# A change to a kernel

A Trainium2 kernel in Tile for eight cores. Each change is traced through the code before it is run; then its result is given, and at the end why.

## The inputs

From the reference program:

~~~python
kernel_name = 'mk_macaron_d1_jaxref_r8_a60bdd'
~~~

The reference program's inputs, by name, type and shape, before any split over the cores:

~~~text
L0_attn_x: bfloat16 [1, 2048, 128]
L0_attn_wq: bfloat16 [128, 128]
L0_attn_w_down: bfloat16 [128, 64]
L0_attn_wk_up: bfloat16 [64, 128]
L0_attn_wv_up: bfloat16 [64, 128]
L0_attn_wo: bfloat16 [128, 128]
L0_ffn_in_proj_w: bfloat16 [384, 128]
L0_ffn_in_proj_b: bfloat16 [384]
L0_ffn_out_proj_w: bfloat16 [128, 128]
L0_ffn_out_proj_b: bfloat16 [128]
L0_ffn_ln1_g: bfloat16 [128]
L0_ffn_ln1_b: bfloat16 [128]
L0_ffn_ln2_g: bfloat16 [128]
L0_ffn_ln2_b: bfloat16 [128]
L0_ffn_wg: bfloat16 [128, 8]
L0_ffn_w1: bfloat16 [8, 128, 512]
L0_ffn_b1: bfloat16 [8, 512]
L0_ffn_w2: bfloat16 [8, 512, 128]
L0_ffn_b2: bfloat16 [8, 128]
~~~

## The kernel

This version passes the check below. Lines that stand in the diff are not repeated here, as marked.

~~~python
import numpy as np
import ml_dtypes
import concourse.bass as bass
from concourse import mybir
from contextlib import ExitStack
BF = mybir.dt.bfloat16
F32 = mybir.dt.float32
U32 = mybir.dt.uint32
ALU = mybir.AluOpType
AF = mybir.ActivationFunctionType
ALL = [list(range(8))]
CORES = ("core_a", "core_b", "hbm")
SCALE = float(1.0 / np.sqrt(np.float32(8.0)))
def input_shard_spec():
    return {
        "L0_ffn_w1": (CORES, None, None),
        "L0_ffn_w2": (CORES, None, None),
        "L0_ffn_b1": (CORES, None),
        "L0_ffn_b2": (CORES, None),
    }
def _shared_table():
# ... lines 22 to 49 stand in the diff
    I = {k.replace("L0_ffn_", "").replace("L0_attn_", "a_"): v for k, v in ins.items()}
    out = outs[0]
    bf = ml_dtypes.bfloat16
    shared_d = nc.inline_tensor(_shared_table().astype(bf), name="shared_tab")
    core_d = nc.inline_tensor(_core_table().astype(bf), name="core_tab")
    with ExitStack() as es:
        wp = es.enter_context(tc.sbuf_pool(name="wp", bufs=1))
        sp = es.enter_context(tc.sbuf_pool(name="sp", bufs=2))
        pp = es.enter_context(tc.sbuf_pool(name="pp", bufs=6))
        psS = es.enter_context(tc.psum_pool(name="psS", bufs=3))
        psA = es.enter_context(tc.psum_pool(name="psA", bufs=1))
        psM = es.enter_context(tc.psum_pool(name="psM", bufs=1))
        def W(shape, dt=BF, name=None):
            return wp.tile(shape, dt, name=name)
        def M(dt=F32, wide=True):
            n = 512 if dt == F32 else 1024
# ... lines 66 to 113 stand in the diff
        mhalf = W([128, 1], F32, "mhalf")
        nc.vector.memset(mhalf[:], -0.5)
        ones = W([128, 128], BF, "ones")
        nc.vector.memset(ones[:], 1.0)
        onesH = W([128, 4, 32], BF, "onesH")
        nc.vector.memset(onesH[:], 0.0)
        for hh in range(4):
            nc.vector.memset(onesH[:, hh, 8 * hh : 8 * hh + 8], 1.0)
        ident32 = W([128, 128], F32, "ident32")
# ... lines 123 to 128 stand in the diff
        Kall = [W([128, 8, 128], BF, f"K{a}") for a in range(2)]
        Vall = [W([128, 8, 128], BF, f"V{a}") for a in range(2)]
        Fall = [W([64, 8, 2, 128], BF, f"F{a}") for a in range(2)]
        nc.vector.memset(b12all[:], 0.0)
        for f in range(2):
            for a in range(2):
                nc.vector.memset(Call[f][a][:], 0.0)
        shared_outs = [W12all, b12all, *Call[0], *Call[1], *Kall, *Vall, *Fall]
        cc = es.enter_context(
# ... lines 138 to 154 stand in the diff
        nc.vector.tensor_copy(owT[:], owT_p[:, 0:128])
        wf_p = M()
        nc.tensor.matmul(wf_p[:, 0:128], wv_s[:], owT[:], start=True, stop=True)
        G = W([128, 128], F32, "G")
        nc.vector.tensor_tensor(G[:], wf_p[:, 0:128], ident32[:], op=ALU.add)
        M1_p = M()
# ... lines 161 to 235 stand in the diff
                if shadow:
                    nc.vector.tensor_copy(o, i)
                else:
                    nc.scalar.copy(o, i)
            xT_p = m(BF if idn is ident else F32)
# ... lines 241 to 247 stand in the diff
            z = m()
# ... lines 249 to 255 stand in the diff
            nT_p = m()
            nc.tensor.transpose(nT_p[:, 0:128], n1[:], ident32[:])
# ... lines 258 to 264 stand in the diff
            mx = sp.tile([128, 8], F32, name="mx")
# ... lines 266 to 277 stand in the diff
            y1 = sp.tile([128, 128], F32, name="y1")
            nc.gpsimd.tensor_tensor(y1[:], n1[:], g1b, op=ALU.mult)
# ... lines 280 to 289 stand in the diff
            pm = sp.tile([128, 8, 128], BF, name="pm")
            for h in range(2):
                P = m()
                nc.tensor.matmul(P[:, 0:512], yTb[:], W12all[:, 4 * h : 4 * h + 4, :].rearrange("p e k -> p (e k)"), start=True, stop=False)
                nc.tensor.matmul(P[:, 0:512], ones[:], b12all[:, 4 * h : 4 * h + 4, :].rearrange("p e k -> p (e k)"), start=False, stop=True)
                nc.vector.tensor_tensor(
                    pm[:, 4 * h : 4 * h + 4, :],
                    P[:, 0:512].rearrange("p (e k) -> p e k", e=4),
                    oh[:, 4 * h : 4 * h + 4].unsqueeze(2).to_broadcast([128, 4, 128]),
                    op=ALU.mult,
                )
                yield
            osel_p = m()
            for e in range(8):
                nc.tensor.matmul(osel_p[:, 0:128], ident, pm[:, e, :], start=e == 0, stop=e == 7)
            if shadow:
                osel = sp.tile([128, 128], F32, name="osel")
                nc.vector.tensor_copy(osel[:], osel_p[:, 0:128])
                osel = osel[:]
            else:
# ... lines 310 to 319 stand in the diff
            gk = sp.tile([128, 1], F32, name="gk")
            nc.vector.tensor_tensor(gk[:], keep[:], gate[:], op=ALU.mult)
# ... lines 322 to 328 stand in the diff
            yield
# ... lines 330 to 336 stand in the diff
            m3, r3 = stats(x1[a][:], "3", shadow)
            xn = sp.tile([128, 128], BF, name="xn")
            nc.vector.tensor_scalar(xn[:], x1[a][:], m3, r3, op0=ALU.subtract, op1=ALU.mult)
            xT_p = m(BF)
            nc.tensor.transpose(xT_p[:, 0:128], xn[:], ident)
            xnT = sp.tile([128, 128], BF, name="xnT")
            nc.vector.tensor_copy(xnT[:], xT_p[:, 0:128])
            yield
            qk_p = m()
            for w in range(4):
                nc.tensor.matmul(qk_p[:, w * 128 : w * 128 + 128], wqk[:, w, :], xnT[:], start=True, stop=True)
            cs_ = ct[:, a * 256 : a * 256 + 256]
            abk = sp.tile([128, 256], F32, name="abk")
            nc.vector.tensor_tensor(abk[:], qk_p[:, 0:256], cs_, op=ALU.mult)
            kx = sp.tile([128, 128], BF, name="kx")
            nc.vector.tensor_tensor(kx[:], abk[:, 0:128], abk[:, 128:256], op=ALU.add)
# ... lines 353 to 360 stand in the diff
            nc.tensor.matmul(v_p[:, 0:128], xnT[:], wvv[:], start=True, stop=True)
            v = sp.tile([128, 128], BF, name="v")
            if shadow:
                nc.vector.tensor_copy(v[:], v_p[:, 0:128])
# ... lines 365 to 383 stand in the diff
            blocks = [(b, j, h) for b in range(a + 1) for j in range(4) for h in range(2)]
            units = []
            two = []
            for blk in blocks:
# ... lines 388 to 429 stand in the diff
                    where[(blk, g)] = P[:, q // per, (q % per) * n : (q % per) * n + n]
            def pv(blk):
                b, j, h = blk
                j0 = j if b == a else 0
                for which in range(2):
# ... lines 435 to 441 stand in the diff
                                src,
                                start=not started and which == 0 and hh == 0,
                                stop=blk == blocks[-1] and which == 1 and hh == 3,
                                skip_group_check=True,
                            )
                started.append(blk)
            lag = 3
            for n in range(len(units) + lag):
                if n < len(units):
                    qk(units[n])
                if n >= lag:
                    for blk in units[n - lag][3]:
                        pv(blk)
                fill()
            R = sp.tile([128, 128], F32, name="R")
            nc.vector.reciprocal(R[:], acc[:, 1, :])
            On = sp.tile([128, 128], BF, name="On")
            nc.vector.tensor_tensor(
                On[:].rearrange("p (i j two) -> p j i two", j=4, two=2),
                acc[:, 0, :].rearrange("p (j i two) -> p j i two", j=4, two=2),
                R[:].rearrange("p (j i two) -> p j i two", j=4, two=2),
# ... lines 463 to 474 stand in the diff
        def chain(*gens):
            for g in gens:
                yield from g
        def zipped(g0, g1, lead):
            n = 0
            for _ in g0:
# ... lines 481 to 494 stand in the diff
~~~

## The check

Each version is built for the chip and then run in the instruction-level simulator with its race detector on. The run must end, and the outputs must be finite and agree with the reference within bounds. A version can fail by a data race, a semaphore race, a deadlock, NaN or inf, wrong values, a read of memory that it has not written, or a refusal by the build. The simulator fills memory that was never written with NaN and refuses most reads of bytes that still belong to an earlier tile. Tile gives a tile its slot at its first write; tiles of one tag take their slots in the order in which the code first writes them, while other ready work may be reordered; a deadlock over slots is found when the kernel is built.

## Change 1, to the kernel above

~~~diff
--- before.py
+++ after.py
@@ -22,28 +22,32 @@
     p = np.arange(128)
     ident = np.eye(128)
     center = np.eye(128) - 1.0 / 128
-    j = p // 2 % 4
-    before = ((j[:, None] == j[None]) & (p[:, None] < p[None])).astype(float)
-    page = (j[:, None] == np.arange(4)[None]).astype(float)
-    head = ((p[:, None] // 8) % 4 == np.arange(4)[None]).astype(float)
+    both = []
+    for j in (p % 4, p // 2 % 4):
+        both.append(((j[:, None] == j[None]) & (p[:, None] < p[None])).astype(float))
+        both.append((j[:, None] == np.arange(4)[None]).astype(float))
+    perm = np.zeros((128, 128))
+    perm[p, p // 8 * 8 + p % 4 * 2 + p // 4 % 2] = 1
+    head = (p[:, None] // 8 % 8 == np.arange(8)[None]).astype(float)
     iota = np.tile(np.arange(8.0), (128, 1))
-    return np.concatenate([ident, center, before, page, head, iota], 1).astype(np.float32)
+    return np.concatenate([ident, center, both[0], both[2], perm, both[1], both[3], head, iota], 1).astype(np.float32)
 def _core_table():
     p = np.arange(128)
     inv = 1.0 / 10000.0 ** (np.arange(0, 8, 2, dtype=np.float32) / 8)
     freq = inv[(p % 8) // 2]
-    out = np.zeros((8, 128, 768), np.float32)
+    out = np.zeros((8, 128, 896), np.float32)
     for c in range(8):
         for a in range(2):
-            tok = ((4 * a + p // 2 % 4) * 256 + 32 * c + p // 8 * 2 + p % 2).astype(np.float32)
+            tok = ((4 * a + p % 4) * 256 + 32 * c + p // 4).astype(np.float32)
             ang = (tok[None] * freq[:, None]).astype(np.float32)
             out[c, :, a * 256 : a * 256 + 128] = np.cos(ang)
             out[c, :, a * 256 + 128 : a * 256 + 256] = np.sin(ang)
         out[c, 0, 512:640] = np.where(p // 16 > c, -30000.0, 0.0)
-        jj = p // 2 % 4
-        for r in range(8):
-            for j in range(4):
-                out[c, r * 4 + j, 640:768] = (j < jj) | ((j == jj) & (r < c))
+        out[c, 64, 512:640] = out[c, 0, 512:640]
+        for f, jj in enumerate((p % 4, p // 2 % 4)):
+            for r in range(8):
+                for j in range(4):
+                    out[c, r * 4 + j, 640 + 128 * f : 768 + 128 * f] = (j < jj) | ((j == jj) & (r < c))
     return out
 def kernel(tc, ins, outs):
     nc = tc.nc
@@ -66,48 +70,48 @@
             if wide:
                 return psS.tile([128, 2 * n], dt, name="S", tag="S")
             return psM.tile([128, n], dt, name="m", tag="m")
+        sh = W([128, 664], BF, "sh")
+        nc.scalar.dma_start(out=sh[:], in_=shared_d[:, :])
+        ident, center, perm = sh[:, 0:128], sh[:, 128:256], sh[:, 512:640]
+        before = sh[:, 256:384], sh[:, 384:512]
+        page = sh[:, 640:644], sh[:, 644:648]
+        head, iota = sh[:, 648:656], sh[:, 656:664]
+        wv_s, ow_s = W([128, 128], BF, "wv_s"), W([128, 128], BF, "ow_s")
+        nc.scalar.dma_start(out=ow_s[:], in_=I["out_proj_w"][:, :])
+        nc.scalar.dma_start(out=wv_s[:], in_=I["in_proj_w"][256:384, :])
+        w1_s, w2_s = W([128, 512], BF, "w1_s"), W([128, 4, 128], BF, "w2_s")
+        nc.scalar.dma_start(out=w1_s[:], in_=I["w1"][0])
+        nc.scalar.dma_start(out=w2_s[:], in_=I["w2"][0].rearrange("(f p) k -> p f k", p=128))
         nc.scalar.preload_act_table_set("natural_log_exp_and_others")
-        sh = W([128, 400], BF, "sh")
-        nc.sync.dma_start(out=sh[:], in_=shared_d[:, :])
-        ident, center, before = sh[:, 0:128], sh[:, 128:256], sh[:, 256:384]
-        page, head, iota = sh[:, 384:388], sh[:, 388:392], sh[:, 392:400]
-        wv_s, ow_s = W([128, 128], BF, "wv_s"), W([128, 128], BF, "ow_s")
-        nc.sync.dma_start(out=ow_s[:], in_=I["out_proj_w"][:, :])
-        nc.sync.dma_start(out=wv_s[:], in_=I["in_proj_w"][256:384, :])
         pid = nc.sync.partition_id()
-        xv = I["a_x"][0].rearrange("(a j r i two) d -> r a two i j d", a=2, r=8, i=16, two=2)
+        xv = I["a_x"][0].rearrange("(a j r i) d -> r a i j d", a=2, r=8, i=32)
         x_in = []
         for a in range(2):
             t = W([128, 128], BF, f"x{a}")
-            for two in range(2):
-                half = t[:].rearrange("(n two) d -> two n d", two=2)[two]
-                nc.sync.dma_start(out=half, in_=xv[bass.ds(pid, 1), a, two])
+            nc.sync.dma_start(out=t[:], in_=xv[bass.ds(pid, 1), a])
             x_in.append(t)
-        ct = W([128, 768], BF, "ct")
+        ct = W([128, 896], BF, "ct")
         nc.sync.dma_start(out=ct[:], in_=core_d[bass.ds(pid, 1)].rearrange("o p f -> (o p) f"))
-        maskK, prior = ct[:, 512:640], ct[:, 640:768]
-        rows = W([128, 128], BF, "rows")
-        nc.gpsimd.memset(rows[:], 0.0)
-        nc.gpsimd.dma_start(out=rows[4:5, :], in_=I["in_proj_b"][256:384].unsqueeze(0))
-        nc.gpsimd.dma_start(out=rows[9:10, :], in_=I["out_proj_b"][:].unsqueeze(0))
-        nc.gpsimd.dma_start(out=rows[5:6, :], in_=I["ln1_g"][:].unsqueeze(0))
-        nc.gpsimd.dma_start(out=rows[6:7, :], in_=I["ln1_b"][:].unsqueeze(0))
-        nc.gpsimd.dma_start(out=rows[0:4, :], in_=I["b1"][0].rearrange("(f p) -> f p", p=128))
-        nc.gpsimd.dma_start(out=rows[7:8, :], in_=I["ln2_g"][:].unsqueeze(0))
-        nc.gpsimd.dma_start(out=rows[8:9, :], in_=I["ln2_b"][:].unsqueeze(0))
-        w1_s, w2_s = W([128, 512], BF, "w1_s"), W([128, 4, 128], BF, "w2_s")
-        nc.scalar.dma_start(out=w1_s[:], in_=I["w1"][0])
-        nc.scalar.dma_start(out=w2_s[:], in_=I["w2"][0].rearrange("(f p) k -> p f k", p=128))
+        maskK, prior = ct[:, 512:640], (ct[:, 640:768], ct[:, 768:896])
+        rowsA, rowsB = W([128, 128], BF, "rowsA"), W([128, 128], BF, "rowsB")
+        nc.vector.memset(rowsA[:], 0.0)
+        nc.vector.memset(rowsB[:], 0.0)
+        nc.gpsimd.dma_start(out=rowsA[0:1, :], in_=I["in_proj_b"][256:384].unsqueeze(0))
+        nc.gpsimd.dma_start(out=rowsA[1:2, :], in_=I["out_proj_b"][:].unsqueeze(0))
+        nc.gpsimd.dma_start(out=rowsA[2:3, :], in_=I["ln1_g"][:].unsqueeze(0))
+        nc.gpsimd.dma_start(out=rowsA[3:4, :], in_=I["ln1_b"][:].unsqueeze(0))
+        nc.gpsimd.dma_start(out=rowsB[0:4, :], in_=I["b1"][0].rearrange("(f p) -> f p", p=128))
+        nc.gpsimd.dma_start(out=rowsB[4:5, :], in_=I["b2"][:, :])
+        nc.gpsimd.dma_start(out=rowsB[5:6, :], in_=I["ln2_g"][:].unsqueeze(0))
+        nc.gpsimd.dma_start(out=rowsB[6:7, :], in_=I["ln2_b"][:].unsqueeze(0))
         wg_s = W([128, 8], BF, "wg_s")
-        nc.scalar.dma_start(out=wg_s[:], in_=I["wg"][:, :])
+        nc.sync.dma_start(out=wg_s[:], in_=I["wg"][:, :])
         wq_s, wd_s = W([128, 128], BF, "wq_s"), W([128, 64], BF, "wd_s")
         wkv_s, wo_s = W([64, 2, 128], BF, "wkv_s"), W([128, 128], BF, "wo_s")
-        nc.scalar.dma_start(out=wd_s[:], in_=I["a_w_down"][:, :])
-        nc.scalar.dma_start(out=wkv_s[:, 0, :], in_=I["a_wk_up"][:, :])
-        nc.scalar.dma_start(out=wkv_s[:, 1, :], in_=I["a_wv_up"][:, :])
+        nc.sync.dma_start(out=wd_s[:], in_=I["a_w_down"][:, :])
+        nc.sync.dma_start(out=wkv_s[:, 0, :], in_=I["a_wk_up"][:, :])
+        nc.sync.dma_start(out=wkv_s[:, 1, :], in_=I["a_wv_up"][:, :])
         nc.sync.dma_start(out=wq_s[:], in_=I["a_wq"][:, :])
-        b2row = W([1, 128], BF, "b2row")
-        nc.sync.dma_start(out=b2row[:], in_=I["b2"][:, :])
         nc.sync.dma_start(out=wo_s[:], in_=I["a_wo"][:, :])
         eps = W([128, 1], F32, "eps")
         nc.vector.memset(eps[:], 1e-5)
@@ -123,6 +127,9 @@
         nc.vector.tensor_copy(ident32[:], ident)
         center32 = W([128, 128], F32, "center32")
         nc.vector.tensor_copy(center32[:], center)
+        perm32 = W([128, 128], F32, "perm32")
+        iota32 = W([128, 8], U32, "iota32")
+        nc.vector.tensor_copy(iota32[:], iota)
         W12all = W([128, 8, 128], BF, "W12all")
         b12all = W([128, 8, 128], BF, "b12all")
         Call = [[W([128, 8], BF, f"C{f}{a}") for a in range(2)] for f in range(2)]
@@ -138,17 +145,16 @@
             tc.collective(replica_groups=ALL, shared_outs=[t[:] for t in shared_outs], sems=12)
         )
         sem_of = {id(t): cc.sems[n] for n, t in enumerate(shared_outs)}
-        def gather(dst, src, pattern, part=None, **kw):
+        def gather(dst, src, pattern, to=None, **kw):
             s = sem_of[id(dst)]
-            to = dst[:] if part is None else dst[0:part]
-            inc = cc.remote_dma_broadcast_einops(to, src, remote_sem=s, repeat=pattern, **kw)
+            inc = 0
+            for t, f in zip(to or [dst[:]], src if isinstance(src, list) else [src]):
+                inc += cc.remote_dma_broadcast_einops(t, f, remote_sem=s, repeat=pattern, **kw)
             cc.wait_inc(s, inc, acquire=[dst[:]])
-        Qf = [W([128, 4, 4, 128], BF, f"Qf{a}") for a in range(2)]
+        Qf = [W([128, 2, 4, 128], BF, f"Qf{a}") for a in range(2)]
         Vp = [W([128, 8, 4, 4, 32], BF, f"Vp{a}") for a in range(2)]
-        for a in range(2):
-            nc.gpsimd.memset(Qf[a][:], 0.0)
-        for a in range(2):
-            nc.gpsimd.memset(Vp[a][:], 0.0)
+        nc.vector.memset(Vp[0][:], 0.0)
+        nc.gpsimd.memset(Vp[1][:].rearrange("p x g h c -> p (x g h c)").bitcast(F32), 0.0)
         owT_p = M(BF)
         nc.tensor.transpose(owT_p[:, 0:128], ow_s[:], ident)
         owT = W([128, 128], BF, "owT")
@@ -161,75 +167,86 @@
         nc.tensor.matmul(M1_p[:, 0:128], center32[:], G[:], start=True, stop=True)
         M1 = W([128, 128], F32, "M1")
         nc.vector.tensor_copy(M1[:], M1_p[:, 0:128])
-        rows_p = M(BF)
-        nc.tensor.transpose(rows_p[:, 0:128], rows[:], ident)
-        cols = W([128, 10], F32, "cols")
-        nc.vector.tensor_copy(cols[:], rows_p[:, 0:10])
-        colsb = W([128, 10], BF, "colsb")
-        nc.vector.tensor_copy(colsb[:], rows_p[:, 0:10])
-        g1c, b1c = cols[:, 5:6], cols[:, 6:7]
+        rowsA_p = M(BF)
+        nc.tensor.transpose(rowsA_p[:, 0:128], rowsA[:], ident)
+        cols = W([128, 4], F32, "cols")
+        nc.vector.tensor_copy(cols[:], rowsA_p[:, 0:4])
+        bvb = W([128, 1], BF, "bvb")
+        nc.vector.tensor_copy(bvb[:], rowsA_p[:, 0:1])
+        g1c, b1c = cols[:, 2:3], cols[:, 3:4]
+        def row(rows, n):
+            return ident[:, n : n + 1].to_broadcast([128, 128]), rows[:]
         bias_p = M()
-        nc.tensor.matmul(bias_p[:, 0:128], colsb[:, 4:5].to_broadcast([128, 128]), owT[:], start=True, stop=False)
-        nc.tensor.matmul(bias_p[:, 0:128], ident[:, 9:10].to_broadcast([128, 128]), rows[:], start=False, stop=True)
+        nc.tensor.matmul(bias_p[:, 0:128], bvb[:].to_broadcast([128, 128]), owT[:], start=True, stop=False)
+        nc.tensor.matmul(bias_p[:, 0:128], *row(rowsA, 1), start=False, stop=True)
         biasbc = W([128, 128], F32, "biasbc")
         nc.scalar.copy(biasbc[:], bias_p[:, 0:128])
         wg32 = W([128, 8], F32, "wg32")
-        nc.gpsimd.tensor_copy(wg32[:], wg_s[:])
-        w1T_p = M(BF)
-        for f in range(4):
-            nc.tensor.transpose(w1T_p[:, f * 128 : f * 128 + 128], w1_s[:, f * 128 : f * 128 + 128], ident)
-        w1T = W([128, 512], BF, "w1T")
-        nc.scalar.copy(w1T[:], w1T_p[:, 0:512])
-        w12_p = M()
-        for f in range(4):
-            nc.tensor.matmul(w12_p[:, 0:128], w1T[:, f * 128 : f * 128 + 128], w2_s[:, f, :], start=f == 0, stop=f == 3)
-        w12 = W([128, 128], BF, "w12")
-        nc.scalar.copy(w12[:], w12_p[:, 0:128])
-        gather(W12all, w12[:], "R p f -> S p R f")
-        b12_p = M()
-        for f in range(4):
-            nc.tensor.matmul(b12_p[0:1, 0:128], colsb[:, f : f + 1], w2_s[:, f, :], start=f == 0, stop=f == 3)
-        b12 = W([1, 128], BF, "b12")
-        nc.vector.tensor_tensor(b12[:], b12_p[0:1, 0:128], b2row[:], op=ALU.add)
-        gather(b12all, b12[:], "R p f -> S p R f", part=1)
-        rep_p = M()
-        for n, src in enumerate((5, 6, 7, 8)):
-            nc.tensor.matmul(
-                rep_p[:, n * 128 : n * 128 + 128], ident[:, src : src + 1].to_broadcast([128, 128]), rows[:], start=True, stop=True
-            )
+        w12, b12 = W([128, 128], BF, "w12"), W([1, 128], BF, "b12")
         rep = W([128, 4, 128], F32, "rep")
-        nc.scalar.copy(rep[:, 0:2, :].rearrange("p a b -> p (a b)"), rep_p[:, 0:256])
-        nc.scalar.mul(rep[:, 2:4, :].rearrange("p a b -> p (a b)"), rep_p[:, 256:512], 0.5)
         g1b, b1b, g2h, b2h = (rep[:, n, :] for n in range(4))
         wqk = W([128, 4, 128], BF, "wqk")
-        wdT_p = M(BF)
-        nc.tensor.transpose(wdT_p[0:64, 0:128], wd_s[:], ident)
-        wdT = W([64, 128], BF, "wdT")
-        nc.scalar.copy(wdT[:], wdT_p[0:64, 0:128])
-        wkv_p = M()
-        nc.tensor.matmul(wkv_p[:, 0:256], wdT[:], wkv_s[:].rearrange("p a b -> p (a b)"), start=True, stop=True)
         wvv = W([128, 128], BF, "wvv")
-        nc.scalar.copy(wvv[:], wkv_p[:, 128:256])
-        nc.scalar.copy(wqk[:, 0, :], wkv_p[:, 0:128])
-        nc.gpsimd.tensor_copy(wqk[:, 2, :], wq_s[:])
-        for w in (0, 2):
-            pair = lambda n: wqk[:, n, :].rearrange("p (m two) -> p m two", two=2)
-            nc.gpsimd.tensor_scalar(pair(w + 1)[:, :, 0], pair(w)[:, :, 1], -1.0, None, op0=ALU.mult)
-            nc.gpsimd.tensor_copy(pair(w + 1)[:, :, 1], pair(w)[:, :, 0])
-        def stats(src, nm, shadow):
+        def setup():
+            w1T_p = M(BF)
+            for f in range(4):
+                nc.tensor.transpose(w1T_p[:, f * 128 : f * 128 + 128], w1_s[:, f * 128 : f * 128 + 128], ident)
+            w1T = W([128, 512], BF, "w1T")
+            nc.scalar.copy(w1T[:], w1T_p[:, 0:512])
+            yield
+            w12_p = M()
+            for f in range(4):
+                nc.tensor.matmul(w12_p[:, 0:128], w1T[:, f * 128 : f * 128 + 128], w2_s[:, f, :], start=f == 0, stop=f == 3)
+            nc.scalar.copy(w12[:], w12_p[:, 0:128])
+            gather(W12all, w12[:], "R p f -> S p R f")
+            nc.vector.tensor_copy(wg32[:], wg_s[:])
+            yield
+            colB_p = M(BF)
+            nc.tensor.transpose(colB_p[:, 0:128], rowsB[:], ident)
+            colsb = W([128, 4], BF, "colsb")
+            nc.scalar.copy(colsb[:], colB_p[:, 0:4])
+            b12_p = M()
+            for f in range(4):
+                nc.tensor.matmul(b12_p[0:1, 0:128], colsb[:, f : f + 1], w2_s[:, f, :], start=f == 0, stop=False)
+            nc.tensor.matmul(b12_p[0:1, 0:128], ident[:, 4:5], rowsB[:], start=False, stop=True)
+            nc.scalar.copy(b12[:], b12_p[0:1, 0:128])
+            gather(b12all, b12[:], "R p f -> S p R f", to=[b12all[0:1]])
+            yield
+            rep_p = M()
+            for n, src in enumerate((row(rowsA, 2), row(rowsA, 3), row(rowsB, 5), row(rowsB, 6))):
+                nc.tensor.matmul(rep_p[:, n * 128 : n * 128 + 128], *src, start=True, stop=True)
+            nc.scalar.copy(rep[:, 0:2, :].rearrange("p a b -> p (a b)"), rep_p[:, 0:256])
+            nc.scalar.mul(rep[:, 2:4, :].rearrange("p a b -> p (a b)"), rep_p[:, 256:512], 0.5)
+            yield
+            wdT_p = M(BF)
+            nc.tensor.transpose(wdT_p[0:64, 0:128], wd_s[:], ident)
+            wdT = W([64, 128], BF, "wdT")
+            nc.scalar.copy(wdT[:], wdT_p[0:64, 0:128])
+            wkv_p = M()
+            nc.tensor.matmul(wkv_p[:, 0:256], wdT[:], wkv_s[:].rearrange("p a b -> p (a b)"), start=True, stop=True)
+            nc.scalar.copy(wvv[:], wkv_p[:, 128:256])
+            nc.scalar.copy(wqk[:, 0, :], wkv_p[:, 0:128])
+            nc.scalar.copy(wqk[:, 2, :], wq_s[:])
+            yield
+            for w in (0, 2):
+                pair = lambda n: wqk[:, n, :].rearrange("p (m two) -> p m two", two=2)
+                nc.scalar.mul(pair(w + 1)[:, :, 0], pair(w)[:, :, 1], -1.0)
+                nc.scalar.copy(pair(w + 1)[:, :, 1], pair(w)[:, :, 0])
+            yield
+        def stats(src, nm, pool):
             s6 = sp.tile([128, 6], F32, name="s6")
             nc.vector.bn_stats(s6[:], src)
             mv = sp.tile([128, 2], F32, name="mv" + nm)
             nc.vector.bn_aggr(mv[:], s6[:])
             r = sp.tile([128, 1], F32, name="r" + nm)
-            if shadow:
+            if pool:
                 nc.gpsimd.tensor_tensor(r[:], mv[:, 1:2], eps[:], op=ALU.add)
                 nc.gpsimd.tensor_tensor(r[:], r[:], mhalf[:], op=ALU.pow)
             else:
                 nc.scalar.activation(r[:], mv[:, 1:2], AF.Ln, bias=eps[:])
                 nc.scalar.activation(r[:], r[:], AF.Exp, scale=-0.5)
             return mv[:, 0:1], r[:]
-        def ffn(f, a, xin, idn, dst, shadow):
+        def ffn(f, a, xin, idn, dst, shadow, pool):
             def m(dt=F32):
                 return M(dt, wide=not shadow)
             def copy(o, i):
@@ -241,7 +258,7 @@
             nc.tensor.transpose(xT_p[:, 0:128], xin, idn)
             xT = sp.tile([128, 128], F32, name="xT")
             copy(xT[:], xT_p[:, 0:128])
-            _, r0 = stats(xin, "0", shadow)
+            _, r0 = stats(xin, "0", pool in (1, 3))
             xb = sp.tile([128, 128], F32, name="xb")
             nc.gpsimd.tensor_tensor(xb[:], xin, b2h, op=ALU.add)
             yield
@@ -249,7 +266,7 @@
             nc.tensor.matmul(z[:, 0:128], xT[:], M1[:], start=True, stop=True)
             u = sp.tile([128, 128], F32, name="u")
             nc.vector.scalar_tensor_tensor(u[:], z[:, 0:128], r0, biasbc[:], op0=ALU.mult, op1=ALU.add)
-            m1, r1 = stats(u[:], "1", shadow)
+            m1, r1 = stats(u[:], "1", pool in (1, 3))
             n1 = sp.tile([128, 128], F32, name="n1")
             nc.vector.tensor_scalar(n1[:], u[:], m1, r1, op0=ALU.subtract, op1=ALU.mult)
             yield
@@ -258,7 +275,7 @@
             yT = sp.tile([128, 128], F32, name="yT")
             nc.vector.tensor_scalar(yT[:], nT_p[:, 0:128], g1c, b1c, op0=ALU.mult, op1=ALU.add)
             yTb = sp.tile([128, 128], BF, name="yTb")
-            nc.gpsimd.tensor_copy(yTb[:], yT[:])
+            (nc.vector.tensor_copy if pool in (1, 3) else nc.scalar.copy)(yTb[:], yT[:])
             yield
             lg = m()
             nc.tensor.matmul(lg[:, 0:8], yT[:], wg32[:], start=True, stop=True)
@@ -266,12 +283,10 @@
             nc.vector.max(mx[:], lg[:, 0:8])
             ix = sp.tile([128, 8], U32, name="ix")
             nc.vector.max_index(ix[:], mx[:], lg[:, 0:8])
-            ixf = sp.tile([128, 1], F32, name="ixf")
-            nc.vector.tensor_copy(ixf[:], ix[:, 0:1])
             oh = sp.tile([128, 8], BF, name="oh")
-            nc.vector.tensor_scalar(oh[:], iota, ixf[:], None, op0=ALU.is_equal)
+            nc.vector.tensor_tensor(oh[:], iota32[:], ix[:, 0:1].to_broadcast([128, 8]), op=ALU.is_equal)
             nmx = sp.tile([128, 1], F32, name="nmx")
-            nc.gpsimd.tensor_scalar(nmx[:], mx[:, 0:1], -1.0, None, op0=ALU.mult)
+            nc.vector.tensor_scalar(nmx[:], mx[:, 0:1], -1.0, None, op0=ALU.mult)
             ex = sp.tile([128, 8], F32, name="ex")
             es_ = sp.tile([128, 1], F32, name="es_")
             nc.scalar.activation(ex[:], lg[:, 0:8], AF.Exp, bias=nmx[:], accum_out=es_[:])
@@ -280,10 +295,10 @@
             nc.gpsimd.tensor_tensor(y1[:], y1[:], b1b, op=ALU.add)
             yield
             cnt = m()
-            nc.tensor.matmul(cnt[0:4, 0:8], page, oh[:], start=True, stop=True)
+            nc.tensor.matmul(cnt[0:4, 0:8], page[f], oh[:], start=True, stop=True)
             cs = sp.tile([4, 8], BF, name="cs")
             nc.vector.tensor_copy(cs[:], cnt[0:4, 0:8])
-            gather(Call[f][a], cs[:], "R p f -> S (R p) f", part=32)
+            gather(Call[f][a], cs[:], "R p f -> S (R p) f", to=[Call[f][a][0:32]])
             gate = sp.tile([128, 1], F32, name="gate")
             nc.vector.reciprocal(gate[:], es_[:])
             yield
@@ -310,10 +325,10 @@
                 osel = osel_p[:, 0:128]
             yield
             loc = m()
-            nc.tensor.matmul(loc[:, 0:8], before, oh[:], start=True, stop=False)
+            nc.tensor.matmul(loc[:, 0:8], before[f], oh[:], start=True, stop=False)
             if a == 1:
                 nc.tensor.matmul(loc[:, 0:8], ones[:], Call[f][0][:], start=False, stop=False)
-            nc.tensor.matmul(loc[:, 0:8], prior, Call[f][a][:], start=False, stop=True)
+            nc.tensor.matmul(loc[:, 0:8], prior[f], Call[f][a][:], start=False, stop=True)
             kj = sp.tile([128, 8], F32, name="kj")
             keep = sp.tile([128, 1], F32, name="keep")
             nc.vector.scalar_tensor_tensor(kj[:], loc[:, 0:8], 256.0, oh[:], op0=ALU.is_lt, op1=ALU.mult, accum_out=keep[:])
@@ -322,7 +337,7 @@
             u2 = sp.tile([128, 128], F32, name="u2")
             nc.vector.scalar_tensor_tensor(u2[:], osel, gk[:], y1[:], op0=ALU.mult, op1=ALU.add)
             yield
-            m2, r2 = stats(u2[:], "2", shadow)
+            m2, r2 = stats(u2[:], "2", pool >= 2)
             t = sp.tile([128, 128], F32, name="t")
             nc.vector.scalar_tensor_tensor(t[:], u2[:], m2, g2h, op0=ALU.subtract, op1=ALU.mult)
             nc.vector.scalar_tensor_tensor(dst, t[:], r2, xb[:], op0=ALU.mult, op1=ALU.add)
@@ -330,7 +345,6 @@
         x1 = [W([128, 128], F32, f"x1{a}") for a in range(2)]
         x2 = [W([128, 128], F32, f"x2{a}") for a in range(2)]
         y3 = [W([128, 128], BF, f"y3{a}") for a in range(2)]
-        headb = head
         def qkv(a, shadow):
             def m(dt=F32):
                 return M(dt, wide=not shadow)
@@ -353,8 +367,8 @@
             gather(Kall[a], kx[:], "R p t -> S p R t")
             abq = sp.tile([128, 256], F32, name="abq")
             nc.vector.tensor_tensor(abq[:], qk_p[:, 256:512], cs_, op=ALU.mult)
-            qx = sp.tile([128, 4, 16, 2], BF, name="qx")
-            perm = lambda ap: ap.rearrange("p (i j two) -> p j i two", j=4, two=2)
+            qx = sp.tile([128, 4, 32], BF, name="qx")
+            perm = lambda ap: ap.rearrange("p (i j) -> p j i", j=4)
             nc.vector.tensor_tensor(qx[:], perm(abq[:, 0:128]), perm(abq[:, 128:256]), op=ALU.add)
             yield
             v_p = m()
@@ -365,19 +379,18 @@
             else:
                 nc.scalar.copy(v[:], v_p[:, 0:128])
             gather(Vall[a], v[:], "R (i jh) f -> S (R i) jh f", sizes={"jh": 8, "i": 16})
-            for g in range(4):
-                rs = slice(32 * g, 32 * g + 32)
+            for gl in range(2):
                 nc.vector.tensor_tensor(
-                    Qf[a][rs, g, :, :],
-                    qx[rs].rearrange("p j i two -> p (j i two)").unsqueeze(1).to_broadcast([32, 4, 128]),
-                    headb[rs].unsqueeze(2).to_broadcast([32, 4, 128]),
+                    Qf[a][:, gl, :, :],
+                    qx[:].rearrange("p j i -> p (j i)").unsqueeze(1).to_broadcast([128, 4, 128]),
+                    head[:, 4 * gl : 4 * gl + 4].unsqueeze(2).to_broadcast([128, 4, 128]),
                     op=ALU.mult,
                 )
             yield
             flat = Vp[a][:].rearrange("p x g h c -> p (x g) (h c)")
             vsrc = Vall[a][:].rearrange("p x (g c) -> p (x g) c", g=4)
             for hh in range(4):
-                nc.gpsimd.tensor_copy(flat[:, :, 40 * hh : 40 * hh + 8], vsrc[:, :, 8 * hh : 8 * hh + 8])
+                nc.vector.tensor_copy(flat[:, :, 40 * hh : 40 * hh + 8], vsrc[:, :, 8 * hh : 8 * hh + 8])
             yield
         def attend(a, fill):
             acc = psA.tile([128, 2, 128], F32, name="acc")
@@ -388,42 +401,48 @@
                 b, j, h = blk
                 nj = 4 - j if b == a else 4
                 if nj >= 3:
-                    units.append(([(blk, 0), (blk, 1)], nj * 128, 1, []))
-                    units.append(([(blk, 2), (blk, 3)], nj * 128, 1, [blk]))
+                    units.append(([(blk, 0), (blk, 2)], nj * 128, 1, []))
+                    units.append(([(blk, 1), (blk, 3)], nj * 128, 1, [blk]))
                 elif nj == 2:
-                    units.append(([(blk, g) for g in range(4)], 256, 2, [blk]))
+                    units.append(([(blk, g) for g in (0, 1, 2, 3)], 256, 2, [blk]))
                 else:
                     two.append(blk)
                     if len(two) == 2:
-                        units.append(([(bk, g) for bk in two for g in range(4)], 128, 4, list(two)))
+                        units.append(([(bk, g) for g in range(4) for bk in two], 128, 4, list(two)))
             where = {}
             started = []
             def qk(unit):
                 pieces, n, per, _ = unit
                 S = psS.tile([128, 2, 512], F32, name="S", tag="S")
-                for q, (blk, g) in enumerate(pieces):
-                    b, j, h = blk
-                    j0 = j if b == a else 0
-                    diag = b == a
-                    lhsT = Kall[b][:].rearrange("p r (i x) -> p (r i) x", x=8)[:, :, 2 * j + h]
-                    dst = S[:, q // per, (q % per) * n : (q % per) * n + n]
-                    nc.tensor.matmul(
-                        dst,
-                        lhsT,
-                        Qf[a][:, g, :, 32 * j0 : 128],
-                        start=True,
-                        stop=not diag,
-                        skip_group_check=True,
-                    )
-                    if diag:
-                        nc.tensor.matmul(
-                            dst.rearrange("p (h c) -> p h c", h=4)[:, :, 0:32],
-                            maskK,
-                            ones[:].rearrange("p (h c) -> p h c", h=4),
-                            start=False,
-                            stop=True,
-                            skip_group_check=True,
-                        )
+                half = len(pieces) // 2
+                for step in range(2):
+                    for q0 in range(half):
+                        for q in (q0, q0 + half):
+                            blk, g = pieces[q]
+                            b, j, h = blk
+                            diag = b == a
+                            if step and not diag:
+                                continue
+                            rows = slice(0, 64) if g < 2 else slice(64, 128)
+                            dst = S[:, q // per, (q % per) * n : (q % per) * n + n]
+                            if step == 0:
+                                nc.tensor.matmul(
+                                    dst,
+                                    Kall[b][rows].rearrange("p r (i x) -> p (r i) x", x=8)[:, :, 4 * h + j],
+                                    Qf[a][rows, g % 2, :, 32 * (j if diag else 0) : 128],
+                                    start=q % per == 0,
+                                    stop=not diag,
+                                    skip_group_check=True,
+                                )
+                            else:
+                                nc.tensor.matmul(
+                                    dst.rearrange("p (h c) -> p h c", h=4)[:, :, 0:32],
+                                    maskK[rows],
+                                    ones[rows].rearrange("p (h c) -> p h c", h=4),
+                                    start=False,
+                                    stop=True,
+                                    skip_group_check=True,
+                                )
                 P = pp.tile([128, 2, 512], BF, name="P")
                 nc.scalar.activation(P[:, :, 0 : per * n], S[:, :, 0 : per * n], AF.Exp, scale=SCALE)
                 for q, (blk, g) in enumerate(pieces):
@@ -435,7 +454,7 @@
                     for hh in range(4):
                         for g in range(4):
                             src = where[(blk, g)].rearrange("p (h c) -> p h c", h=4)[:, hh, :]
-                            lhsT = Vp[b][:, 2 * j + h, g, hh, :] if which == 0 else onesH[:, hh, :]
+                            lhsT = Vp[b][:, 4 * h + j, g, hh, :] if which == 0 else onesH[:, hh, :]
                             nc.tensor.matmul(
                                 acc[32 * g : 32 * g + 32, which, 32 * j0 : 128],
                                 lhsT,
@@ -463,12 +482,14 @@
                 op=ALU.mult,
             )
             at_p = M(wide=False)
-            nc.tensor.matmul(at_p[:, 0:128], On[:], wo_s[:], start=True, stop=True)
-            nc.vector.tensor_tensor(x2[a][:], x1[a][:], at_p[:, 0:128], op=ALU.add)
+            nc.tensor.matmul(at_p[:, 0:128], perm32[:], x1[a][:], start=True, stop=False)
+            nc.tensor.matmul(at_p[:, 0:128], On[:], wo_s[:], start=False, stop=True)
+            nc.vector.tensor_copy(x2[a][:], at_p[:, 0:128])
         def finish(a):
             gather(Fall[a], y3[a][:], "R (ij two) f -> S ij R two f", sizes={"two": 2})
             ov = out[0].rearrange("(a j r i two) d -> a i j r (two d)", a=2, r=8, i=16, two=2)
             nc.sync.dma_start(out=ov[a], in_=Fall[a][:].rearrange("p r two d -> p r (two d)"))
+        nc.vector.tensor_copy(perm32[:], perm)
         def run(gen):
             for _ in gen:
                 pass
@@ -481,14 +502,22 @@
                 n += 1
                 if n > lead:
                     next(g1, None)
-        first = chain(ffn(0, 0, x_in[0][:], ident, x1[0][:], False), qkv(0, False))
-        second = chain(ffn(0, 1, x_in[1][:], ident, x1[1][:], True), qkv(1, True))
-        zipped(first, second, 2)
+        first = chain(ffn(0, 0, x_in[0][:], ident, x1[0][:], False, 0), qkv(0, False))
+        second = chain(ffn(0, 1, x_in[1][:], ident, x1[1][:], True, 2), qkv(1, True))
+        prep = setup()
+        next(first)
+        next(prep)
+        next(prep)
+        next(first)
+        next(prep)
+        next(prep)
+        second = chain(prep, second)
+        zipped(first, second, 0)
         attend(0, lambda: next(second, None))
         run(second)
-        third = chain(ffn(1, 0, x2[0][:], ident32[:], y3[0][:], True))
+        third = ffn(1, 0, x2[0][:], ident32[:], y3[0][:], True, 3)
         attend(1, lambda: next(third, None))
         run(third)
         finish(0)
-        run(ffn(1, 1, x2[1][:], ident32[:], y3[1][:], False))
+        run(ffn(1, 1, x2[1][:], ident32[:], y3[1][:], False, 0))
         finish(1)
~~~

### Trace

1. Hunks in order.
 - Tables: `sh` grows to 664 columns and `ct` to 896; phase 0 uses a new token order.
 - Loads: `rows` splits into `rowsA` and `rowsB`, and several DMAs change queue.
 - New `perm32` and `iota32`.
 - `gather` takes lists through `to`.
 - `Qf` shrinks to [128, 2, 4, 128]; the `Vp` memsets change engine.
 - Weight preparation moves into a generator `setup()`, with `w12`, `b12`, `rep`, `wqk` and `wvv` allocated outside it.
 - `stats` and `ffn` take `pool`; `oh` becomes a uint32 compare; `page`, `before` and `prior` are indexed by `f`.
 - `qkv` and `attend`: new key index `4 * h + j`, scores on 64-row slices with new `start` flags, and the residual added by a `perm32` matmul.
 - The driver interleaves `first`, `prep` and `second`.

2. Table offsets. The concatenation is ident 0:128, center 128:256, both[0] 256:384, both[2] 384:512, perm 512:640, both[1] 640:644, both[3] 644:648, head 648:656, iota 656:664. The slices of `sh` name the same ranges. In `ct`, 640 + 128*f for f = 0, 1 ends at 896, which equals the tile width. These match.

3. Token order. `xv` puts token (j, i) on partition 4*i + j, and `tok` uses `p % 4` and `p // 4`, which agrees. For p = 8*i16 + 4*two + j, `perm[p, q]` has q = 8*i16 + 2*j + two. So `perm32.T @ x1` moves rows into the old order, which is the order that the `On` rearrange produces. Phase 1 then uses `page[1]`, `before[1]` and `prior[1]`, built with `p // 2 % 4`. Spot check p = 13: i16 = 1, two = 1, j = 1, q = 11; in the old order 11 = 8 + 2*1 + 1. Closed.

4. Scores. Does a 64-row contraction still select the right heads? `head[p, 4*gl + hh]` is 1 where `p // 8 % 8 == 4*gl + hh`. Rows 0:64 therefore hold groups 0 and 1, and rows 64:128 hold groups 2 and 3. `rows = slice(0, 64) if g < 2 else slice(64, 128)` with `g % 2` picks the same group. `maskK` now carries its row at partitions 0 and 64, so each half adds it exactly once.

5. Can two row tiles meet in one PSUM bank? The Trainium skill's PSUM page says that different row tiles cannot access one bank at the same time.
 - nj >= 3, per = 1: pieces (0, 2) or (1, 3) put the low group in `S[:, 0]` and the high group in `S[:, 1]`.
 - nj = 2, per = 2: groups 0 and 1 go to bank 0, 2 and 3 to bank 1.
 - nj = 1, per = 4: q = 0..3 are groups 0, 0, 1, 1, and q = 4..7 are 2, 2, 3, 3.
 Every bank sees one row tile within a unit, and between units an ACT read of the slot separates the writers.

6. Flags. With per = 4 the step-0 issue order is q = 0, 4, 1, 5, 2, 6, 3, 7. q = 0 and q = 4 carry `start=True`, each first in its bank. The rest find clear bits and overwrite disjoint columns, and the masks then add in step 1. This matches the skill's rule of using `first_mm` only on the first matmul in a bank. Closed.

7. PSUM slots in `setup`. Each of `w1T_p`, `w12_p`, `colB_p`, `b12_p`, `rep_p`, `wdT_p` and `wkv_p` is consumed before the next `yield`. `first` holds `osel_p` across yields, leaving two of the three S slots. No slot cycle shows.

8. Driver order, by hand. The code traces in this order:
 - `next(first)` #1
 - `next(prep)` #1, then #2
 - `next(first)` #2
 - `next(prep)` #3, then #4
 - `zipped(first, second, 0)`.
 The yields of `setup()` give #1 = `w1T`, #2 = `w12` with its gather and `wg32`, #3 = `colsb` and `b12`, #4 = `rep`, #5 = `wdT`, `wvv` and parts of `wqk`, #6 = the rotated `wqk`.

9. Does every consumer in `first` come after its producer? `wg32` is written in prep #2. It is read at `lg`, whose segment is the fourth of `ffn`, so that is after. `wqk` and `wvv` come with prep #5 and #6, reached in the first two trips of `zipped`, long before `qkv`. `y1` reads `g1b` and `b1b` in segment four, after prep #4.

10. Segment one of `ffn(0, 0, ...)`: does it read anything from `setup`? Its printed lines run from `xT_p = m(...)` through the transpose, `copy(xT[:], ...)`, `stats(xin, "0", ...)` and then `nc.gpsimd.tensor_tensor(xb[:], xin, b2h, op=ALU.add)`, followed by the first `yield` and `z = m()`. The hunk at old line 241 covers 241 to 247 and `xT_p` stands directly before it, so no earlier `yield` exists between the helpers and `xb`. `b2h` is `rep[:, 3, :]`, from `g1b, b1b, g2h, b2h = (rep[:, n, :] for n in range(4))`.

11. Who writes `rep[:, 3, :]`? Only `nc.scalar.mul(rep[:, 2:4, :]..., rep_p[:, 256:512], 0.5)` in `setup`, traced in prep #4. The read of `xb` is traced in `next(first)` #1, before any call on `prep`. A generator runs nothing until its first `next`, so creating it with `prep = setup()` writes nothing.
 Before the change, `rep` was filled in straight-line code ahead of every `ffn`. Now `rep = W([128, 4, 128], F32, "rep")` is only allocated when the read is traced.

12. Can the scheduler save it by placing the write first? Dependencies are taken from traced order. The read has no earlier writer, so nothing orders it after one, and the later write becomes a write after this read. A tile has its slot from its first write, and the read comes before that. The read therefore takes never-written bytes on every schedule.

13. Remaining places. `second` reads `b2h` only after `prep` is exhausted in `chain(prep, second)`, so it is sound. `perm32` is written before the first `attend`. `iota32` is written before `oh`. The group mixing a float32 matmul and a bf16 matmul into `at_p` writes fp32 PSUM, with `start` on the first matmul only.

14. Weighing. Tables, permutation, row tiles, flags and slots all close. The driver starts `first` before `prep` has filled `rep`, and segment one adds `b2h` into `xb`. That is certain on every schedule and sits at the first `ffn` segment, ahead of any NaN reaching an output. The forecast is a read of memory that was never written; a refusal while building, because the tile has no slot yet, is the less likely form of the same fault.

Verdict before the run: it reads memory that it has not written, or goes out of bounds (chance of passing: 4 in 100).

### Result

The version read memory that it had not written, or went out of bounds.

~~~text
concourse.bass_interp.WorkerFailure: Worker process crashed during simulation: 1 (exit code 1), 2 (exit code 1), 3 (exit code 1), 4 (exit code 1), 5 (exit code 1), 6 (exit code 1), 7 (exit code 1), 8 (exit code 1)
Worker 1 raised RuntimeError: Attempt to read data for sbuf tensor rep_225 (id: 54) accessed memory that's uninitialized
(The other workers' errors are in this exception's `raised`, and on stderr.)
~~~

## Trying a fix

Steps 10 and 11 found this fault: `rep_225` in worker 1's message is the tile `rep`, and all eight workers crashed. A repair must trace the `b2h` read after the write of `rep`; moving `xb` beside `y1` keeps the new driver order.

~~~diff
--- before.py
+++ after.py
@@ -260,6 +260,4 @@
             copy(xT[:], xT_p[:, 0:128])
             _, r0 = stats(xin, "0", pool in (1, 3))
-            xb = sp.tile([128, 128], F32, name="xb")
-            nc.gpsimd.tensor_tensor(xb[:], xin, b2h, op=ALU.add)
             yield
             z = m()
@@ -294,4 +292,6 @@
             nc.gpsimd.tensor_tensor(y1[:], n1[:], g1b, op=ALU.mult)
             nc.gpsimd.tensor_tensor(y1[:], y1[:], b1b, op=ALU.add)
+            xb = sp.tile([128, 128], F32, name="xb")
+            nc.gpsimd.tensor_tensor(xb[:], xin, b2h, op=ALU.add)
             yield
             cnt = m()
~~~

The fourth segment of `ffn` is traced in `zipped`, after prep #4 has written `rep`, and `xb` is read only at the end of `ffn`. Its input `xin` lies in a tile with its own slot, and the order of the `xb` tiles stays the same, so space and slots are unchanged. The remaining risk is a second fault in the new scores, permutation or uint32 compare, which the early crash would have hidden; the trace closes the first two. Chance of passing: 83 in 100.

The patched version passed the check.

The run confirms that the patch removes the uninitialized read and that the rest of the change passes the check; the patched version was not run on a chip. The patch cures the fault: `xb` is now computed after `rep` is written, and the driver's interleaving stays. It gives up starting the `xb` add in the first segment. Calling `next(prep)` four times before the first `next(first)` would also mend it, at the price of that interleaving.

## Why change 1 failed

The deciding rule comes from the code and the message: a generator body runs nothing until it is advanced, and a read traced before any write of its tile has no writer to wait for. Before the change `rep` was filled in straight-line code, ahead of every `ffn`, so each of its reads was traced after its writes.

A chip would be harmed too (not run): the add would take whatever bytes lay there, and `xb` enters `dst` through `nc.vector.scalar_tensor_tensor(dst, t[:], r2, xb[:], ...)`.

The trace in hindsight. The forecast was right, with the right cause, and steps 10 and 11 decided it.

Step 1 is false in a detail: "the `Vp` memsets change engine". Only `Vp[0]` moves, to `nc.vector`; `Vp[1]` stays on `nc.gpsimd` with a `bitcast(F32)`. Nothing rested on it.

Step 14 left a build refusal open as less likely; the message comes from simulation, so that is settled. No step named a second fault, and the patched version showed none. No verdict rested on left-out lines.

To carry over. When setup code is moved into a generator that a driver interleaves with its consumers, list which `next` call traces each write and check that every read of those tiles is traced later, beginning with the first segment of each consumer.
